# A change to a kernel

A Trainium2 kernel in Tile for eight cores. Each change is traced through the code before it is run; then its result is given, and at the end why.

## The inputs

From the reference program:

~~~python
kernel_name = 'mk_vit_tower_d1_tok_img1024_r4_2910c6'
~~~

The reference program's inputs, by name, type and shape, before any split over the cores:

~~~text
x: bfloat16 [32, 512, 256, 4]
L0_tok_weight: bfloat16 [256, 4]
L0_tok_weighted_sum: bfloat16 [256, 256]
L0_attn_Wq: bfloat16 [256, 256]
L0_attn_bq: bfloat16 [256]
L0_attn_Wk: bfloat16 [256, 256]
L0_attn_bk: bfloat16 [256]
L0_attn_Wv: bfloat16 [256, 256]
L0_attn_bv: bfloat16 [256]
L0_attn_Wo: bfloat16 [256, 256]
L0_attn_bo: bfloat16 [256]
L0_attn_Wpk: bfloat16 [256, 256]
L0_attn_bpk: bfloat16 [256]
L0_attn_Wpq: bfloat16 [256, 256]
L0_attn_bpq: bfloat16 [256]
L0_attn_rel_emb: bfloat16 [128, 256]
L0_attn_ln_g: bfloat16 [256]
L0_attn_ln_b: bfloat16 [256]
L0_ffn_router_w: bfloat16 [256, 8]
L0_ffn_router_b: bfloat16 [8]
L0_ffn_w1: bfloat16 [8, 256, 1024]
L0_ffn_b1: bfloat16 [8, 1024]
L0_ffn_w2: bfloat16 [8, 1024, 256]
L0_ffn_b2: bfloat16 [8, 256]
~~~

## The kernel

This version passes the check below. Parts that the changes do not touch are left out, as marked.

~~~python
import math
import numpy as np
import ml_dtypes
import concourse.bass as bass
from concourse.kernels.custom_comms import mesh
from concourse import mybir
F32 = mybir.dt.float32
BF = mybir.dt.bfloat16
U32 = mybir.dt.uint32
ALU = mybir.AluOpType
ACTF = mybir.ActivationFunctionType
AX = mybir.AxisListType
NPBF = ml_dtypes.bfloat16
GROUP = [list(range(8))]
def input_shard_spec():
    return {
        "x": (("core_a", "core_b", "hbm"), None, None, None),
        "L0_ffn_w1": (("core_a", "core_b", "hbm"), None, None),
        "L0_ffn_b1": (("core_a", "core_b", "hbm"), None),
        "L0_ffn_w2": (("core_a", "core_b", "hbm"), None, None),
        "L0_ffn_b2": (("core_a", "core_b", "hbm"), None),
    }
def _bucket(r):
    a = abs(r)
    if a <= 32:
        b = r
    else:
        b = (math.ceil(math.log(a / 32) / math.log(127 / 32) * 31 - 1e-5) + 32) * (1 if r > 0 else -1)
    return min(127, max(0, b + 64))
# ... lines 30 to 54 left out
def rstd(nc, t):
    nc.scalar.activation(out=t[:], in_=t[:], func=ACTF.Ln)
    nc.scalar.activation(out=t[:], in_=t[:], func=ACTF.Exp, scale=-0.5)
class K:
    pass
def load_consts(tc, k, pool, sp):
# ... lines 61 to 64 left out
    for group, where in (({"ident": ident}, pool), (early, sp), (cs, pool)):
        w = sum(v.shape[1] for v in group.values())
        t = where.tile([128, w], BF, name="c_" + next(iter(group)))
# ... lines 68 to 75 left out
    k.idf = pool.tile([128, 128], F32, name="c_idf")
    nc.gpsimd.tensor_copy(k.idf[:], k.ident)
def load_weights(tc, k, ins, pool):
    nc = tc.nc
    for n in ("Wq", "Wk", "Wv", "Wo", "Wpk", "Wpq"):
        t = pool.tile([128, 2, 256], BF, name="w_" + n)
        nc.gpsimd.dma_start(out=t[:], in_=ins["L0_attn_" + n][:, :].rearrange("(a p) f -> p a f", p=128))
        setattr(k, n, t)
def setup_tables(tc, k, ins, keep, sp):
    nc = tc.nc
    V = nc.vector
    if True:
        pp = k.pp
        rel = sp.tile([128, 256], BF, name="rel")
        nc.scalar.dma_start(out=rel[:], in_=ins["L0_attn_rel_emb"][:, :])
        bc = {}
        for n in ("ln_g", "ln_b", "bpk", "bpq"):
            t = sp.tile([128, 256], BF, name="bc_" + n)
            nc.scalar.dma_start(out=t[:], in_=ins["L0_attn_" + n][:].partition_broadcast(128))
            bc[n] = t
        st = sp.tile([128, 6], F32, name="st")
        mv = sp.tile([128, 2], F32, name="mv")
        V.bn_stats(out=st[:], in_=rel[:])
        V.bn_aggr(out=mv[:], in_=st[:])
        rs = sp.tile([128, 1], F32, name="rs")
        V.tensor_scalar(out=rs[:], in0=mv[:, 1:2], scalar1=1e-5, scalar2=None, op0=ALU.add)
        rstd(nc, rs)
        re0 = sp.tile([128, 256], F32, name="re0")
        V.tensor_scalar(out=re0[:], in0=rel[:], scalar1=mv[:, 0:1], scalar2=rs[:], op0=ALU.subtract, op1=ALU.mult)
        V.tensor_tensor(out=re0[:], in0=re0[:], in1=bc["ln_g"][:], op=ALU.mult)
        re = sp.tile([128, 256], BF, name="re")
        V.tensor_tensor(out=re[:], in0=re0[:], in1=bc["ln_b"][:], op=ALU.add)
        yield
        pt = pp.tile([128, 4, 256], BF, name="pt", tag="sm")
        for a in range(2):
            nc.tensor.transpose(pt[:, 0, a * 128:(a + 1) * 128], re[:, a * 128:(a + 1) * 128], k.ident)
        reT = sp.tile([128, 256], BF, name="reT")
        V.tensor_copy(reT[:], pt[:, 0, :])
        P = {}
        for n in ("pk", "pq"):
            yield
            ps = pp.tile([128, 256], F32, name="ps_" + n, tag="sm")
            W = k.Wpk if n == "pk" else k.Wpq
            for a in range(2):
                nc.tensor.matmul(ps[:], reT[:, a * 128:(a + 1) * 128], W[:, a, :], start=(a == 0), stop=(a == 1))
            t = sp.tile([128, 256], BF, name="t_" + n)
            V.tensor_tensor(out=t[:], in0=ps[:], in1=bc["b" + n][:], op=ALU.add)
            P[n] = t
        k.tabX = nc.dram_tensor("tabX", [256, 512], BF)
        k.tabY = nc.dram_tensor("tabY", [16, 32, 512], BF)
        zr = sp.tile([128, 16, 136], BF, name="zr")
# ... lines 127 to 130 left out
        k.pds = [[nc.dram_tensor(f"pd{i}_{t}", [4, 128, 512], BF) for t in range(4)] for i in range(3)]
        dpk = sp.tile([128, 2], F32, name="dpk")
        for n, g, dram in (("pk", k.gx, k.tabX), ("pq", k.gy, k.tabY)):
            for a in range(2):
                yield
                ps = pp.tile([128, 512], F32, name="ps_tab", tag="sm")
                nc.tensor.matmul(ps[:], P[n][:, a * 128:(a + 1) * 128], g[:], start=True, stop=True)
                t = sp.tile([128, 512], BF, name="t_tab", bufs=2)
# ... lines 139 to 145 left out
        cols = sp.tile([128, 2, 3, 8], BF, name="cols")
        yield
        ps2 = pp.tile([128, 2, 2], F32, name="ps2", tag="sm")
        for a in range(2):
            nc.tensor.matmul(ps2[:, a, :], P["pq"][:, a * 128:(a + 1) * 128], k.e2, start=True, stop=True)
        pq2 = sp.tile([128, 2, 2], F32, name="pq2")
# ... lines 152 to 156 left out
        k.WqE = keep.tile([128, 2, 16, 32], BF, name="WqE")
        k.WkE = keep.tile([128, 2, 16, 32], BF, name="WkE")
# ... lines 159 to 161 left out
        for W, E, lo, hi in ((k.Wq, k.WqE, 0, 1), (k.Wk, k.WkE, 1, 3)):
# ... lines 163 to 165 left out
            wT = sp.tile([128, 2, 256], BF, name="wT" + nm)
            yield
            pt = pp.tile([128, 4, 256], BF, name="pt", tag="sm")
# ... lines 169 to 173 left out
            pe = pp.tile([128, 2, 16, 3], F32, name="pe", tag="sm")
# ... lines 175 to 181 left out
        bcol = sp.tile([128, 2, 2], BF, name="bcol")
# ... lines 183 to 185 left out
        pd = pp.tile([1, 3, 16, 4], F32, name="pd", tag="sm")
# ... lines 187 to 195 left out
        brow = sp.tile([128, 16, 4, 32], F32, name="brow")
        nc.scalar.dma_start(out=brow[0:96:32].rearrange("v h r d -> v (h r d)"), in_=bc0[:, :])
        brb = sp.tile([1, 2, 256], BF, name="brb")
# ... lines 199 to 206 left out
        bd = nc.dram_tensor("bext_rows", [48, 128], F32)
        nc.sync.dma_start(out=bd[:, :].rearrange("(v a) b -> v (a b)", v=3), in_=brow[0:96:32].rearrange("v h r d -> v (h r d)"))
        k.bext = keep.tile([128, 48], F32, name="bext")
        brt = sp.tile([48, 128], F32, name="brt")
# ... lines 211 to 215 left out
        pb = pp.tile([128, 48], F32, name="pb", tag="sm")
        nc.tensor.transpose(pb[:], brt[:], k.idf[0:48, 0:48])
        V.tensor_copy(k.bext[:], pb[:])
        k.rowm = keep.tile([128, 2], F32, name="rowm")
# ... lines 220 to 222 left out
        k.ksc = keep.tile([128, 2], F32, name="ksc")
# ... lines 224 to 228 left out
        k.WoP = keep.tile([128, 8, 256], BF, name="WoP")
        for b in range(4):
            nc.sync.dma_start(out=k.WoP[32 * b:32 * b + 32, :, :], in_=ins["L0_attn_Wo"][:, :].rearrange("(i r) o -> r i o", r=32))
        bvb = sp.tile([128, 2, 2], BF, name="bvb")
# ... lines 233 to 235 left out
        po = pp.tile([128, 2], F32, name="po", tag="sm")
# ... lines 237 to 239 left out
        k.bo2 = keep.tile([128, 2], F32, name="bo2")
        V.tensor_tensor(out=k.bo2[:], in0=po[:], in1=bvb[:, 1, :], op=ALU.add)
# ... lines 242 to 244 left out
def put_values(nc, k, t, pv):
    src = pv[:].rearrange("p u (i o d) -> p u i o d", o=2, d=16)
    dst = k.Va[:, t:t + 2, :, :].rearrange("p u (i o) r -> p u i o r", o=2)
    for o in range(2):
        nc.scalar.copy(dst[:, :, :, o, 16 * o:16 * o + 16], src[:, :, :, o, :])
def tok_stage(tc, k, ins, sp, side):
    nc = tc.nc
    V = nc.vector
    T = nc.tensor
    pp = k.pp
    wd = sp.tile([128, 2, 4], F32, name="wd")
    V.tensor_copy(wd[:], k.wdb[:])
    wsT = sp.tile([128, 2, 256], BF, name="wsT")
# ... lines 258 to 260 left out
    def trans(c, n):
        if n == 0:
            xts[c] = sp.tile([128, 2, 4, 512], BF, name="xT", bufs=2)
        i, d = n // 4, n % 4
        if d % 2 == 0:
            pxs[c] = pp.tile([128, 1024], BF, name="px", bufs=2)
# ... lines 267 to 276 left out
    def mix(c, u):
        a, d = u // 4, u % 4
        cs = slice(c * 512, (c + 1) * 512)
        ph = pp.tile([128, 512], F32, name="ph", bufs=3)
        for i in range(2):
            T.matmul(ph[:], wsT[:, i, a * 128:(a + 1) * 128], xts[c][:, i, d, :], start=(i == 0), stop=(i == 1))
        if d == 0:
            nc.scalar.activation(out=k.hT[:, a, cs], in_=ph[:], func=ACTF.Copy, scale=wd[:, a, 0:1])
        else:
            V.scalar_tensor_tensor(out=k.hT[:, a, cs], in0=ph[:], scalar=wd[:, a, d:d + 1], in1=k.hT[:, a, cs], op0=ALU.mult, op1=ALU.add)
    def norm(c):
        cs = slice(c * 512, (c + 1) * 512)
        hb = sp.tile([128, 2, 512], BF, name="hb", bufs=2)
        sq = sp.tile([128, 2, 512], BF, name="sq", bufs=2)
        pm = pp.tile([128, 512], F32, name="pm")
        p2 = pp.tile([128, 512], F32, name="p2", tag="p2")
# ... lines 293 to 298 left out
        ms = sp.tile([128, 512], F32, name="ms", bufs=2)
        m2 = sp.tile([128, 512], F32, name="m2", bufs=2)
        nc.scalar.copy(ms[:], pm[:])
        nc.scalar.activation(out=m2[:], in_=pm[:], func=ACTF.Square)
        V.scalar_tensor_tensor(out=m2[:], in0=p2[:], scalar=1e-5, in1=m2[:], op0=ALU.add, op1=ALU.subtract)
        rstd(nc, m2)
        for a in range(2):
            xc = sp.tile([128, 512], F32, name="xc", bufs=2)
            nc.gpsimd.tensor_tensor(out=xc[:], in0=k.hT[:, a, cs], in1=ms[:], op=ALU.subtract)
            V.tensor_tensor(out=k.xh[:, a, cs], in0=xc[:], in1=m2[:], op=ALU.mult)
    def values(c, t):
        pv = pp.tile([128, 2, 256], F32, name="pv", tag="p2")
        for u in range(2):
            for a in range(2):
                o = c * 512 + (t + u) * 128
                T.matmul(pv[:, u, :], k.xh[:, a, o:o + 128], k.Wv[:, a, :], start=(a == 0), stop=(a == 1), skip_group_check=True)
        put_values(nc, k, c * 4 + t, pv)
    with tc.manual_schedule(engines={mybir.EngineType.PE}):
        pw = pp.tile([128, 1024], BF, name="px", bufs=2)
# ... lines 318 to 337 left out
def attention(tc, k, mode="plain", flag=None):
    nc = tc.nc
    V = nc.vector
    T = nc.tensor
# ... lines 342 to 344 left out
    with tc.sbuf_pool(name="atts", bufs=1) as sp, tc.psum_pool(name="attp", bufs=1) as pp:
        def project(W, h):
            p = pp.tile([128, 512], F32, name="prep")
            for a in range(2):
                for b in range(4):
                    T.matmul(p[32 * b:32 * b + 32, :], W[:, a, h, :], k.xh[:, a, b * 512:(b + 1) * 512], start=(a == 0), stop=(a == 1), skip_group_check=True)
            return p
        def prep_q(h, st):
            pq = project(k.WqE, h)
            st.qs = sp.tile([128, 512], BF, name="qs", bufs=4)
            nc.scalar.activation(out=st.qs[:], in_=pq[:], func=ACTF.Identity, bias=k.bext[:, h:h + 1])
            if mode == "shift":
                for b in range(4):
                    nc.sync.dma_start(out=st.qs[32 * b + 19:32 * b + 21, :], in_=k.mq[h, :, b, :])
            dram = qd[h]
            nc.sync.dma_start(out=dram[:, :, :].rearrange("r b t -> b r t"), in_=st.qs[:])
            k.later.append(lambda: spread_q(h, st))
        def spread_q(h, st):
            rep = sp.tile([128, 4, 512], BF, name="rep", bufs=2)
            a0 = qd[h][:, :, :]
            nc.sync.dma_start(out=rep[:].rearrange("p b t -> p (b t)"), in_=bass.AP(tensor=a0.tensor, offset=0, ap=[[0, 8], [2048, 16], [1, 2048]]))
            st.Qd = sp.tile([128, 4, 512], BF, name="dgq", bufs=3)
            m = k.rmask
            mb = bass.AP(tensor=m.tensor, offset=m.offset, ap=[list(m.ap[0]), [0, 64], [1, 8]])
            for b in range(4):
                eng = V if h == 0 and b > 0 else nc.gpsimd
                eng.tensor_tensor(out=st.Qd[:, b, :].rearrange("p (g r) -> p g r", r=8), in0=rep[:, b, :].rearrange("p (g r) -> p g r", r=8), in1=mb, op=ALU.mult)
        def prep_k(h, st):
            pk = project(k.WkE, h)
            st.KR = sp.tile([128, 512], BF, name="KR", bufs=4)
            st.KL = sp.tile([128, 256], BF, name="KL", bufs=4)
            V.tensor_scalar(out=st.KR[:], in0=pk[:], scalar1=k.ksc[:, 0:1], scalar2=k.bext[:, 16 + h:17 + h], op0=ALU.mult, op1=ALU.add)
            V.tensor_scalar(out=st.KL[:], in0=pk[:, 256:512], scalar1=k.ksc[:, 1:2], scalar2=k.bext[:, 32 + h:33 + h], op0=ALU.mult, op1=ALU.add)
            st.Y = sp.tile([128, 4, 4, 384], BF, name="Y", bufs=3)
        def tables(h):
            st = K()
            st.h = h
            st.TY = sp.tile([128, 377], BF, name="TY", bufs=3)
            a0 = k.tabY[:, :, :]
            nc.sync.dma_start(out=st.TY[:], in_=bass.AP(tensor=a0.tensor, offset=h * 32 * 512, ap=[[0, 4], [512, 32], [1, 377]]))
            st.WX = sp.tile([128, 504], BF, name="WX", bufs=3)
            a0 = k.tabX[:, :]
            nc.sync.dma_start(out=st.WX[:], in_=bass.AP(tensor=a0.tensor, offset=h * 16 * 512, ap=[[1, 8], [512, 16], [1, 504]]))
            return st
        def pfast(st, kt):
            st.ysb = sp.tile([128, 4, 377], BF, name="ysb", bufs=3)
            tiles = {}
            if kt % 2:
                py = pp.tile([128, 2, 512], F32, name="py")
                tiles = {0: py[:, 0, 0:377], 1: py[:, 1, 0:377]}
            for b in range(4):
                if b not in tiles:
                    tiles[b] = pp.tile([128, 4, 128], F32, name=f"ps{b}")[:].rearrange("p a b -> p (a b)")[:, 0:377]
# ... lines 398 to 406 left out
        def pstage(st, kt, bp):
            if bp == 0:
                st.ysb = sp.tile([128, 4, 377], BF, name="ysb", bufs=3)
            py = pp.tile([128, 2, 512], F32, name="py")
            for i in range(2):
                b = 2 * bp + i
                T.matmul(py[:, i, 0:377], st.KR[32 * b:32 * b + 32, kt * 128:(kt + 1) * 128], st.TY[32 * b:32 * b + 32, :], start=True, stop=True)
            V.tensor_copy(st.ysb[:, 2 * bp:2 * bp + 2, :], py[:, :, 0:377])
            if bp == 1:
                pstore(st, kt)
        def pstore(st, kt):
            if True:
                dram = k.pds[st.h % 3][kt]
                nc.sync.dma_start(out=dram[:, :, 0:377].rearrange("b k v -> k b v"), in_=st.ysb[:])
                flush()
                j0, j1 = (128 if kt == 0 else 0), (256 if kt == 3 else 384)
                a0 = dram[:, :, :]
                k.later.append(lambda: nc.sync.dma_start(out=st.Y[:, kt, :, j0:j1], in_=bass.AP(tensor=a0.tensor, offset=127 + j0, ap=[[511, 128], [65536, 4], [1, j1 - j0]])))
        def flush():
            todo, k.later = k.later, []
            for f in todo:
                f()
# ... lines 429 to 434 left out
        def qk(st, c, banks, late):
            for i in range(4):
                for b in range(4):
                    if ((b + c) % 4 == 0) != late:
                        continue
                    if i == 0:
                        banks[b] = pp.tile([128, 4, 128], F32, name=f"ps{b}")
                    kt, qt = groups[(b + c) % 4][2][i]
                    rows = slice(32 * b, 32 * b + 32)
                    lhsT = st.KL[rows, kt * 128 - 256:kt * 128 - 128] if qt < kt - 1 else st.KR[rows, kt * 128:(kt + 1) * 128]
                    T.matmul(banks[b][:, i, :], lhsT, st.qs[rows, qt * 128:(qt + 1) * 128], start=(i == 0), stop=True, skip_group_check=True)
        def bias(st, c, banks, mid):
            probs = [None] * 4
            kw = dict(start=False, stop=True, skip_group_check=True)
            for j in (1, 2, 0, 3):
# ... lines 450 to 467 left out
                pr = sp.tile([128, 4, 128], BF, name="pr", bufs=10)
# ... lines 469 to 471 left out
        def row_max(st):
            mc = sp.tile([128, 16], F32, name="mc", bufs=2)
            for b in range(4):
                mt = pp.tile([128, 4, 128], F32, name="cx")
# ... lines 476 to 478 left out
            mh = sp.tile([128, 2, 16], BF, name="mh", bufs=2)
# ... lines 480 to 482 left out
            mp = pp.tile([32, 128], BF, name="prep")
            T.transpose(mp[:], mh[:].rearrange("p i c -> p (i c)"), k.ident)
            mr = sp.tile([32, 128], BF, name="mr", bufs=2)
            V.tensor_copy(mr[:], mp[:])
            nc.sync.dma_start(out=k.mq[st.h, :, :, :].rearrange("i b (t q) -> (i b t) q", q=128), in_=mr[:])
        def ctx(st, c, probs):
            if mode == "max":
                if c == 3:
                    row_max(st)
                return
            if c == 0:
                st.cx = pp.tile([128, 512], F32, name="cx")
            for i in range(4):
                for b in range(4):
                    kt, qt = groups[(b + c) % 4][2][i]
                    T.matmul(st.cx[32 * b:32 * b + 32, qt * 128:(qt + 1) * 128], k.Va[:, b * 4 + kt, st.h, :], probs[b][:, i, :], start=(c == 0 and i == 0), stop=True, skip_group_check=True)
            if c == 3:
                cx = st.cx
                sh = sp.tile([128, 512], F32, name="sh", bufs=2)
                odd = st.h % 2
                V.stream_shuffle(out=sh[:], in_=cx[:], mask=shufs[odd])
                if mode == "plain":
                    k.later.append(lambda: nc.sync.dma_start(out=k.chk[:, st.h, :], in_=sh[0:128:32, :]))
                ls = sp.tile([128, 512], F32, name="ls", bufs=2)
                nc.scalar.activation(out=ls[:], in_=sh[:], func=ACTF.Ln)
                nc.scalar.activation(out=ls[:], in_=ls[:], func=ACTF.Exp, scale=-1.0)
                i = st.h // 2
                if odd:
                    cb = sp.tile([128, 512], BF, name="cb", bufs=2)
                    V.scalar_tensor_tensor(out=cb[:], in0=cx[:], scalar=k.rowm[:, 1:2], in1=ls[:], op0=ALU.mult, op1=ALU.mult)
                    eng = V if i == 7 else nc.gpsimd
                    eng.tensor_tensor(out=k.cn[:, i, :], in0=k.cn[:, i, :], in1=cb[:], op=ALU.add)
                else:
                    V.scalar_tensor_tensor(out=k.cn[:, i, :], in0=cx[:], scalar=k.rowm[:, 0:1], in1=ls[:], op0=ALU.mult, op1=ALU.mult)
        with tc.manual_schedule(engines={mybir.EngineType.PE, mybir.EngineType.SP}):
# ... lines 518 to 528 left out
            for t in (0, 2) if mode == "plain" else ():
                pv = pp.tile([128, 2, 256], F32, name="prep")
# ... lines 531 to 536 left out
            def pnext():
                if not todo:
                    flush()
                else:
                    h, kt, bp = todo.pop(0)
                    pstage(sts[h], kt, bp)
            prev = None
            for h in range(16):
                st = sts[h]
                if mode == "max":
                    st.mx = sp.tile([128, 4, 512], F32, name="mx", bufs=2)
                    nc.gpsimd.memset(st.mx[:], -3.0e38)
                for c in range(4):
                    banks = {}
                    qk(st, c, banks, False)
                    pnext()
                    def mid():
                        qk(st, c, banks, True)
                        pnext()
                    probs = bias(st, c, banks, mid)
                    if h == 0:
                        pnext()
# ... lines 559 to 561 left out
                    if h + 2 < 16:
# ... lines 563 to 565 left out
                        if c == 1:
                            prep_q(h + 2, sts[h + 2])
                    if mode == "plain" and c == 2 and 4 <= h < 12:
                        split(nc, k, (h - 4) // 4, (h - 4) % 4)
            ctx(*prev)
            flush()
            if mode != "max":
                return out_proj(tc, k, pp, flag and (lambda: flag(tc, k, pp, sp)))
def split(nc, k, a, b):
    cs = slice(b * 512, (b + 1) * 512)
    G = nc.gpsimd
    G.tensor_scalar(out=k.hT[:, a, cs], in0=k.hT[:, a, cs], scalar1=k.bo2[:, a:a + 1], scalar2=None, op0=ALU.add)
    G.tensor_copy(k.hi[:, a, cs], k.hT[:, a, cs])
    G.tensor_tensor(out=k.lo[:, a, cs], in0=k.hT[:, a, cs], in1=k.hi[:, a, cs], op=ALU.subtract)
def out_proj(tc, k, pp, flag):
    nc = tc.nc
    T = nc.tensor
    kw = dict(stop=True, skip_group_check=True)
    py = None
    pss = {}
    for jj in range(2):
        if jj:
            py = pp.tile([128, 2, 512], F32, name="py")
            pss[1] = [pp.tile([128, 512], F32, name="prep")[:], py[:, 0, :], py[:, 1, :], pp.tile([128, 512], F32, name="cx")[:]]
            pss[1] = [p.rearrange("p (u d) -> p u d", u=2) for p in pss[1]]
        else:
            pss[0] = [pp.tile([128, 4, 128], F32, name=f"ps{b}")[:].rearrange("p (u a) q -> p u (a q)", u=2) for b in range(4)]
    def residual(jj):
        for b in range(4):
            for u in range(2):
                o = 512 * b + 128 * (2 * jj + u)
                for a in range(2):
                    for i, x in enumerate((k.hi, k.lo)):
                        T.matmul(pss[jj][b][:, u, a * 128:(a + 1) * 128], x[:, a, o:o + 128], k.ident, start=(u == 0 and a == 0 and i == 0), **kw)
    def project(jj, pairs):
        for i in pairs:
            for u in range(2):
                o = 128 * (2 * jj + u)
                for b in range(4):
                    T.matmul(pss[jj][b][:, u, :], k.cn[32 * b:32 * b + 32, i, o:o + 128], k.WoP[32 * b:32 * b + 32, i, :], start=False, **kw)
    residual(0)
    project(0, range(8))
    residual(1)
    project(1, range(8))
    result = flag() if flag else None
    for b in range(4):
        nc.vector.tensor_copy(k.h32[:, 0:2, b, :], pss[0][b])
        nc.scalar.copy(k.ht[:, 0:2, b, :], pss[0][b])
    for b in range(4):
        if b < 2:
            nc.vector.tensor_copy(k.h32[:, 2:4, b, :], pss[1][b])
        else:
            nc.scalar.copy(k.h32[:, 2:4, b, :], pss[1][b])
    return result
def unsafe(tc, k, pp, sp):
    nc = tc.nc
    V = nc.vector
    junk = sp.tile([128, 256], BF, name="chkj")
    cnt = sp.tile([128, 2], BF, name="chkc")
    c = k.chk[:].rearrange("p h t -> p (h t)")
    with nc.allow_low_precision(reason="integers up to 256"):
        V.tensor_scalar(out=junk[:], in0=c, scalar1=2.0 ** -60, scalar2=0.0, op0=ALU.is_ge, op1=ALU.add, accum_out=cnt[:, 0:1])
        V.tensor_scalar(out=junk[:], in0=c, scalar1=2.0 ** 60, scalar2=0.0, op0=ALU.is_le, op1=ALU.add, accum_out=cnt[:, 1:2])
    pf = pp.tile([128, 512], F32, name="ps0")
    for i in range(2):
        nc.tensor.matmul(pf[:, 0:1], k.ones, cnt[:, i:i + 1], start=(i == 0), stop=(i == 1))
    flag = sp.tile([128, 1], U32, name="flag")
    V.tensor_scalar(out=flag[:], in0=pf[:, 0:1], scalar1=65535.5, scalar2=None, op0=ALU.is_ge)
    return nc.values_load(flag[0:1, 0:1], min_val=0, max_val=1)
def front(tc, ins, k, keep, tail=None):
    nc = tc.nc
    nc.scalar.preload_act_table_set("natural_log_exp_and_others")
    k.ht = keep.tile([128, 4, 4, 256], BF, name="ht")
    with tc.sbuf_pool(name="mid", bufs=1) as mid:
        k.hT = mid.tile([128, 2, 2048], F32, name="hT")
        k.h32 = k.hT[:].rearrange("p a (j b d) -> p (a j) b d", j=2, d=256)
        k.xh = mid.tile([128, 2, 2048], BF, name="xh")
        k.Va = mid.tile([128, 16, 16, 32], BF, name="Va")
        k.cn = mid.tile([128, 8, 512], BF, name="cn")
        k.hi = mid.tile([128, 2, 2048], BF, name="hi")
        k.lo = mid.tile([128, 2, 2048], BF, name="lo")
        k.tl = mid.tile([128, 4, 4, 256], BF, name="tl")
        k.bn = mid.tile([128, 16, 6], F32, name="bn")
        k.chk = mid.tile([128, 16, 16], F32, name="chk")
        k.qd = [nc.dram_tensor(f"qd{h}", [32, 4, 512], BF) for h in range(16)]
        k.mq = nc.dram_tensor("mq", [16, 2, 4, 512], BF)
        with tc.sbuf_pool(name="pres", bufs=1) as sp, tc.psum_pool(name="pre", bufs=1) as k.pp:
            consts = load_consts(tc, k, keep, sp)
            next(consts)
            k.wsr = sp.tile([128, 2, 256], BF, name="wsr")
            nc.scalar.dma_start(out=k.wsr[:], in_=ins["L0_tok_weighted_sum"][:, :].rearrange("(a p) i -> p a i", p=128))
            k.wdb = sp.tile([128, 2, 4], BF, name="wdb")
            nc.scalar.dma_start(out=k.wdb[:], in_=ins["L0_tok_weight"][:, :].rearrange("(a p) d -> p a d", p=128))
            k.xs = []
            for c in range(4):
                xt = sp.tile([128, 4, 256, 4], BF, name="xt", bufs=4)
                nc.sync.dma_start(out=xt[:], in_=ins["x"][c, :, :, :].rearrange("(t p) i d -> p t i d", p=128))
                k.xs.append(xt)
                if c == 0:
                    for _ in consts:
                        pass
            load_weights(tc, k, ins, keep)
            nc.gpsimd.memset(k.Va[:], 1.0)
            tok_stage(tc, k, ins, sp, setup_tables(tc, k, ins, mid, sp))
        load_ffn(tc, k, ins, keep)
        bad = attention(tc, k, flag=unsafe)
        with tc.If(bad):
            attention(tc, k, "max")
            attention(tc, k, "shift")
        tail()
def load_ffn(tc, k, ins, keep):
    nc = tc.nc
    k.w1 = keep.tile([128, 2, 1024], BF, name="w1")
    nc.gpsimd.dma_start(out=k.w1[:], in_=ins["L0_ffn_w1"][0, :, :].rearrange("(a p) f -> p a f", p=128))
    k.w2 = keep.tile([128, 8, 256], BF, name="w2")
    nc.gpsimd.dma_start(out=k.w2[:], in_=ins["L0_ffn_w2"][0, :, :].rearrange("(a p) f -> p a f", p=128))
    b1 = keep.tile([128, 8], BF, name="b1b")
    nc.gpsimd.dma_start(out=b1[:], in_=ins["L0_ffn_b1"][0, :].rearrange("(a p) -> p a", p=128))
    k.b1 = keep.tile([128, 8], F32, name="b1")
    nc.gpsimd.tensor_copy(k.b1[:], b1[:])
    k.b2 = keep.tile([128, 256], BF, name="b2")
    nc.gpsimd.dma_start(out=k.b2[:], in_=ins["L0_ffn_b2"][0, :].partition_broadcast(128))
    k.rwb = keep.tile([128, 2, 8], BF, name="rwb")
    nc.gpsimd.dma_start(out=k.rwb[:], in_=ins["L0_ffn_router_w"][:, :].rearrange("(a p) e -> p a e", p=128))
    k.rb = keep.tile([128, 8], BF, name="rb")
    nc.gpsimd.dma_start(out=k.rb[:], in_=ins["L0_ffn_router_b"][:].partition_broadcast(128))
def bc(ap, dims):
    return bass.AP(tensor=ap.tensor, offset=ap.offset, ap=[list(ap.ap[0])] + dims)
def parts3(nc, sp, src, n):
    g = [sp.tile([128, n], BF, name=f"g{i}") for i in range(3)]
    r1 = sp.tile([128, n], F32, name="r1")
    nc.gpsimd.tensor_copy(g[0][:], src)
    nc.gpsimd.tensor_tensor(out=r1[:], in0=src, in1=g[0][:], op=ALU.subtract)
    nc.gpsimd.tensor_copy(g[1][:], r1[:])
    nc.gpsimd.tensor_tensor(out=g[2][:], in0=r1[:], in1=g[1][:], op=ALU.subtract)
    return g
def slots_short(tc, k, sp, pp, v, ix, w, sl):
    nc = tc.nc
    V = nc.vector
    N = v.shape[1]
    T = 7
    thr = sp.tile([128, T], F32, name="sthr")
    lo = sp.tile([128, 1], F32, name="slo")
    base_t = sp.tile([128, T], F32, name="sbt")
    cmp = sp.tile([128, T, N], BF, name="scmp")
    cnt = sp.tile([128, T], F32, name="scnt")
    nj = sp.tile([128, T], F32, name="snj")
    ns = sp.tile([128, 1], F32, name="sns")
    V.memset(lo[:], 0.0)
    step = 0.125
    V.tensor_scalar(out=thr[:], in0=k.iota[:, 1:T + 1], scalar1=step, scalar2=None, op0=ALU.mult)
    g = parts3(nc, sp, v[:], N)
    cf = sp.tile([128, N], BF, name="cf")
    for it in range(7):
        V.tensor_tensor(out=cmp[:], in0=bc(v[:], [[0, T], [1, N]]), in1=bc(thr[:], [[1, T], [0, N]]), op=ALU.is_ge)
        if it < 6:
            V.tensor_scalar(out=base_t[:], in0=k.iota[:, 1:T + 1], scalar1=step / 8, scalar2=lo[:], op0=ALU.mult, op1=ALU.add)
        pc = pp.tile([128, T, N], F32, name="pcs", tag="sm")
        nc.tensor.matmul(pc[:], k.ones, cmp[:], start=True, stop=True)
        if it < 3:
            V.max_index(out=ix[:, 8 * it:8 * it + 8], in_max=v[:, 8 * it:8 * it + 8], in_values=w[it])
        V.tensor_reduce(out=cnt[:], in_=pc[:], axis=AX.X, op=ALU.add)
        V.tensor_scalar(out=nj[:], in0=cnt[:], scalar1=511.5, scalar2=0.0, op0=ALU.is_ge, op1=ALU.add, accum_out=ns[:])
        if it < 6:
            V.scalar_tensor_tensor(out=thr[:], in0=bc(ns[:], [[0, T]]), scalar=step, in1=base_t[:], op0=ALU.mult, op1=ALU.add)
        V.scalar_tensor_tensor(out=lo[:], in0=ns[:], scalar=step, in1=lo[:], op0=ALU.mult, op1=ALU.add)
        step /= 8
    m = sp.tile([128, N], F32, name="sm_")
    rc = sp.tile([128, 2], BF, name="src")
    with nc.allow_low_precision(reason="integers up to 24"):
        V.tensor_scalar(out=m[:], in0=v[:], scalar1=lo[:], scalar2=0.0, op0=ALU.is_ge, op1=ALU.add, accum_out=rc[:, 0:1])
    V.tensor_scalar(out=rc[:, 1:2], in0=m[:, N - 1:N], scalar1=1024.0, scalar2=None, op0=ALU.mult)
    pb = pp.tile([128, 2], F32, name="spb", tag="sm")
# ... lines 739 to 741 left out
    flag = sp.tile([128, 1], U32, name="sflag")
    pos = sp.tile([128, N], F32, name="spos")
    V.scalar_tensor_tensor(out=pos[:], in0=k.iota[:, 0:N], scalar=pb[:, 0:1], in1=m[:], op0=ALU.add, op1=ALU.mult)
    V.scalar_tensor_tensor(out=pos[:], in0=m[:], scalar=-1.0, in1=pos[:], op0=ALU.add, op1=ALU.add)
    bq = sp.tile([128, 3, N], F32, name="sbq")
    V.tensor_tensor(out=bq[:], in0=bc(pos[:], [[0, 3], [1, N]]), in1=bc(k.cut, [[1, 3], [0, N]]), op=ALU.is_ge)
    V.tensor_tensor(out=bq[:, 0, :], in0=bq[:, 0, :], in1=bq[:, 1, :], op=ALU.add)
    bqb = sp.tile([128, N], BF, name="sbqb")
    V.tensor_tensor(out=bqb[:], in0=bq[:, 0, :], in1=bq[:, 2, :], op=ALU.add)
    abb = sp.tile([128, N], BF, name="sabb")
    V.scalar_tensor_tensor(out=abb[:], in0=bqb[:], scalar=-128.0, in1=pos[:], op0=ALU.mult, op1=ALU.add)
    V.tensor_scalar(out=flag[:], in0=pb[:, 1:2], scalar1=512.0, scalar2=None, op0=ALU.not_equal)
    nc.gpsimd.tensor_copy(cf[:], ix[:])
    ohB = sp.tile([128, N, 4], BF, name="sohB")
    V.tensor_tensor(out=ohB[:], in0=bc(k.iota, [[0, N], [1, 4]]), in1=bc(bqb[:], [[1, N], [0, 4]]), op=ALU.is_equal)
    R = sp.tile([128, N, 5, 4], BF, name="sR")
    for i, x in enumerate((bc(cf[:], [[1, N], [0, 4]]), bc(k.part, [[0, N], [1, 4]]), bc(g[0][:], [[1, N], [0, 4]]), bc(g[1][:], [[1, N], [0, 4]]), bc(g[2][:], [[1, N], [0, 4]]))):
        nc.gpsimd.tensor_tensor(out=R[:, :, i, :], in0=ohB[:], in1=x, op=ALU.mult)
    pg = pp.tile([128, 20], F32, name="spg", tag="sm")
    for c in range(0, N, 8):
        oh = sp.tile([128, 8, 128], BF, name="soh", bufs=2)
        V.tensor_tensor(out=oh[:], in0=bc(k.iota, [[0, 8], [1, 128]]), in1=bc(abb[:, c:c + 8], [[1, 8], [0, 128]]), op=ALU.is_equal)
# ... lines 764 to 767 left out
def slots_long(tc, k, pp, s, sl):
    nc = tc.nc
    V = nc.vector
    with tc.sbuf_pool(name="longs", bufs=1) as sp:
        T = 7
        lo = sp.tile([128, 1], F32, name="lo")
        V.memset(lo[:], 0.0)
        thr = sp.tile([128, T], F32, name="thr")
        base_t = sp.tile([128, T], F32, name="base_t")
        cnt = sp.tile([128, T], BF, name="cnt")
        junk = sp.tile([128, T, 128], BF, name="junk", tag="ohA", bufs=2)
        ns = sp.tile([128, 1], F32, name="ns")
        nj = sp.tile([128, T], F32, name="nj")
        half = sp.tile([128, 128], BF, name="half")
        nc.gpsimd.memset(half[:], -0.5)
        off = sp.tile([128, T], BF, name="off")
# ... lines 784 to 786 left out
        V.tensor_scalar(out=thr[:], in0=k.iota[:, 1:T + 1], scalar1=step, scalar2=None, op0=ALU.mult)
        for it in range(10):
            if it >= 8:
                V.tensor_scalar(out=thr[:], in0=k.iota[:, 1:T + 1], scalar1=step, scalar2=lo[:], op0=ALU.mult, op1=ALU.add)
            with nc.allow_low_precision(reason="integers up to 128"):
                for j in range(4):
                    V.tensor_scalar(out=junk[:, j, :], in0=s, scalar1=thr[:, j:j + 1], scalar2=0.0, op0=ALU.is_ge, op1=ALU.add, accum_out=cnt[:, j:j + 1])
                for j in range(4, T):
                    nc.scalar.activation(out=junk[:, j, :], in_=s, func=ACTF.Sign, bias=thr[:, j:j + 1], scale=-1.0, accum_out=cnt[:, j:j + 1])
            if it < 7:
                V.tensor_scalar(out=base_t[:], in0=k.iota[:, 1:T + 1], scalar1=step / 8, scalar2=lo[:], op0=ALU.mult, op1=ALU.add)
            pc = pp.tile([128, T], F32, name="pc", tag="sm")
            nc.tensor.matmul(pc[:], k.ones, off[:], start=True, stop=True, skip_group_check=True)
            nc.tensor.matmul(pc[:, 0:4], k.ones, cnt[:, 0:4], start=False, stop=True, skip_group_check=True)
            nc.tensor.matmul(pc[:, 4:T], half[:], cnt[:, 4:T], start=False, stop=True, skip_group_check=True)
            V.tensor_scalar(out=nj[:], in0=pc[:], scalar1=511.5, scalar2=0.0, op0=ALU.is_ge, op1=ALU.add, accum_out=ns[:])
            if it < 7:
                V.scalar_tensor_tensor(out=thr[:], in0=bc(ns[:], [[0, T]]), scalar=step, in1=base_t[:], op0=ALU.mult, op1=ALU.add)
            V.scalar_tensor_tensor(out=lo[:], in0=ns[:], scalar=step, in1=lo[:], op0=ALU.mult, op1=ALU.add)
            step /= 8
        m = sp.tile([128, 128], F32, name="m")
        V.tensor_scalar(out=m[:], in0=s, scalar1=lo[:], scalar2=None, op0=ALU.is_ge)
        inc = sp.tile([128, 128], F32, name="inc")
        V.tensor_tensor_scan(out=inc[:], data0=k.ones, data1=m[:], initial=0.0, op0=ALU.mult, op1=ALU.add)
        rc = sp.tile([128, 1], BF, name="rc")
        V.tensor_copy(rc[:], inc[:, 127:128])
        pb = pp.tile([128, 1], F32, name="pbase", tag="sm")
        nc.tensor.matmul(pb[:], k.ltri, rc[:], start=True, stop=True)
        base = sp.tile([128, 1], F32, name="base")
        V.tensor_copy(base[:], pb[:])
        pos = sp.tile([128, 128], F32, name="pos")
        V.scalar_tensor_tensor(out=pos[:], in0=inc[:], scalar=base[:], in1=m[:], op0=ALU.add, op1=ALU.mult)
        V.tensor_scalar(out=pos[:], in0=pos[:], scalar1=-1.0, scalar2=None, op0=ALU.add)
        bq = sp.tile([128, 3, 128], F32, name="bq")
        for i in range(3):
            V.tensor_scalar(out=bq[:, i, :], in0=pos[:], scalar1=128.0 * (i + 1) - 0.5, scalar2=None, op0=ALU.is_ge)
        V.tensor_tensor(out=bq[:, 0, :], in0=bq[:, 0, :], in1=bq[:, 1, :], op=ALU.add)
        bqb = sp.tile([128, 128], BF, name="bqb")
        V.tensor_tensor(out=bqb[:], in0=bq[:, 0, :], in1=bq[:, 2, :], op=ALU.add)
        ab = sp.tile([128, 128], F32, name="ab")
        V.scalar_tensor_tensor(out=ab[:], in0=bqb[:], scalar=-128.0, in1=pos[:], op0=ALU.mult, op1=ALU.add)
        abb = sp.tile([128, 128], BF, name="abb")
        V.tensor_scalar(out=abb[:], in0=ab[:], scalar1=200.0, scalar2=None, op0=ALU.min)
        ohB = sp.tile([128, 128, 4], BF, name="ohB")
        V.tensor_tensor(out=ohB[:], in0=bc(k.iota, [[0, 128], [1, 4]]), in1=bc(bqb[:], [[1, 128], [0, 4]]), op=ALU.is_equal)
        g = parts3(nc, sp, s, 128)
        R = sp.tile([128, 128, 5, 4], BF, name="R")
        for i, v in enumerate((bc(k.iota, [[1, 128], [0, 4]]), bc(k.part, [[0, 128], [1, 4]]), bc(g[0][:], [[1, 128], [0, 4]]), bc(g[1][:], [[1, 128], [0, 4]]), bc(g[2][:], [[1, 128], [0, 4]]))):
            V.tensor_tensor(out=R[:, :, i, :], in0=ohB[:], in1=v, op=ALU.mult)
        pg = pp.tile([128, 5, 4], F32, name="pg", tag="sm")
        for c in range(0, 128, 8):
            ohA = sp.tile([128, 8, 128], BF, name="ohA", bufs=2)
# ... lines 839 to 842 left out
def post(tc, ins, outs, k):
    nc = tc.nc
    V = nc.vector
    out2 = outs[0][:, :, :].rearrange("b s d -> (b s) d")
    outv = out2.rearrange("(r b j p) d -> j p r b d", r=8, b=4, j=4)
    with tc.sbuf_pool(name="posts", bufs=1) as sp, tc.psum_pool(name="postp", bufs=1) as pp:
        pS = pp.tile([128, 8], F32, name="pS", tag="sm")
        for a in range(2):
            nc.tensor.matmul(pS[:], k.mean, k.rwb[:, a, :], start=(a == 0), stop=(a == 1))
        rwf = sp.tile([128, 2, 8], F32, name="rwf")
        rwc = sp.tile([128, 2, 16], BF, name="rwc")
# ... lines 854 to 856 left out
        V.tensor_tensor(out=rwc[:, :, 8:16], in0=rwf[:], in1=rwc[:, :, 0:8], op=ALU.subtract)
        pl = pp.tile([128, 16, 16], F32, name="pl")
        def gather(j):
            eh = sp.tile([128, 8, 4, 256], BF, name="eh", bufs=2)
            mesh.tile_mesh_allgather_device(tc, eh[:].rearrange("p r b d -> p r (b d)"), k.ht[:, j, :, :].rearrange("p b d -> p (b d)"), "R P F -> S P R F", replica_groups=GROUP)
            for r in range(8):
                nc.sync.dma_start(out=outv[j, :, r, :, :], in_=eh[:, r, :, :])
        def logits(j, bp):
            pt = pp.tile([128, 2, 4, 128], BF, name="pt", bufs=2)
            for i in range(2):
                for a in range(2):
                    for n, x in enumerate((k.ht, k.tl)):
                        nc.tensor.transpose(pt[:, i, 2 * n + a, :], x[:, j, 2 * bp + i, a * 128:(a + 1) * 128], k.ident)
            tT = sp.tile([128, 2, 4, 128], BF, name="tT", bufs=3)
            if bp == 0:
                nc.scalar.copy(tT[:], pt[:])
            else:
                V.tensor_copy(tT[:], pt[:])
            for i in range(2):
                t = 4 * (2 * bp + i) + j
                for a in range(2):
                    nc.tensor.matmul(pl[:, t, :], tT[:, i, a, :], rwc[:, a, :], start=(a == 0), stop=True, skip_group_check=True)
                    nc.tensor.matmul(pl[:, t, 0:8], tT[:, i, 2 + a, :], rwc[:, a, 0:8], start=False, stop=True, skip_group_check=True)
        gather(0)
        for j in (0, 1):
            for b in range(4):
                nc.gpsimd.tensor_tensor(out=k.tl[:, j, b, :], in0=k.h32[:, j, b, :], in1=k.ht[:, j, b, :], op=ALU.subtract)
        for b in range(4):
            nc.scalar.copy(k.ht[:, 2:4, b, :], k.h32[:, 2:4, b, :])
            V.tensor_tensor(out=k.tl[:, 2:4, b, :], in0=k.h32[:, 2:4, b, :], in1=k.ht[:, 2:4, b, :], op=ALU.subtract)
        for j in range(4):
            for b in range(4):
                V.bn_stats(out=k.bn[:, 4 * b + j, :], in_=k.h32[:, j, b, :])
        for j in range(4):
            for bp in range(2):
                logits(j, bp)
        lg = sp.tile([128, 16, 16], F32, name="lg")
        V.tensor_copy(lg[:], pl[:])
        mv = sp.tile([128, 16, 2], F32, name="mvh")
        for t in range(16):
            V.bn_aggr(out=mv[:, t, :], in_=k.bn[:, t, :])
        rs = sp.tile([128, 16], F32, name="rs2")
        V.tensor_scalar(out=rs[:], in0=mv[:, :, 1], scalar1=1e-5, scalar2=None, op0=ALU.add)
        rstd(nc, rs)
        z = sp.tile([128, 16, 8], F32, name="z")
        V.tensor_tensor(out=z[:], in0=lg[:, :, 0:8], in1=lg[:, :, 8:16], op=ALU.add)
        V.tensor_tensor(out=z[:], in0=z[:], in1=bc(rs[:], [[1, 16], [0, 8]]), op=ALU.mult)
        V.tensor_tensor(out=z[:], in0=z[:], in1=bc(k.rb[:], [[0, 16], [1, 8]]), op=ALU.add)
        mx = sp.tile([128, 16], F32, name="mx")
        V.tensor_reduce(out=mx[:], in_=z[:], axis=AX.X, op=ALU.max)
        V.tensor_tensor(out=z[:], in0=z[:], in1=bc(mx[:], [[1, 16], [0, 8]]), op=ALU.subtract)
        ez = sp.tile([128, 16, 8], F32, name="ez")
        nc.scalar.activation(out=ez[:], in_=z[:], func=ACTF.Exp)
        V.tensor_reduce(out=mx[:], in_=ez[:], axis=AX.X, op=ALU.add)
        V.reciprocal(out=mx[:], in_=mx[:])
        sc = sp.tile([128, 8, 16], F32, name="sc")
        V.tensor_tensor(out=sc[:].rearrange("p e t -> p t e"), in0=ez[:], in1=bc(mx[:], [[1, 16], [0, 8]]), op=ALU.mult)
        scx = sp.tile([128, 8, 16], F32, name="scx")
        mesh.tile_mesh_alltoall_device(tc, scx[:], sc[:], replica_groups=GROUP)
        for j in range(1, 4):
            gather(j)
        s = scx[:].rearrange("p r t -> p (r t)")
        N = 24
        v = sp.tile([128, N], F32, name="v")
        ix = sp.tile([128, N], U32, name="ix")
        w = [s] + [sp.tile([128, 128], F32, name=f"rest{i}")[:] for i in range(2)]
# ... lines 923 to 926 left out
        sl = sp.tile([128, 5, 4], F32, name="sl")
        bad = slots_short(tc, k, sp, pp, v, ix, w, sl)
        with tc.If(bad):
            slots_long(tc, k, pp, s, sl)
        idf = sp.tile([128, 4], F32, name="idf")
        V.scalar_tensor_tensor(out=idf[:], in0=sl[:, 0, :], scalar=128.0, in1=sl[:, 1, :], op0=ALU.mult, op1=ALU.add)
        pay = sp.tile([128, 1032], BF, name="pay")
        idu = pay[:, 1024:1032].bitcast(U32)
        V.tensor_copy(idu, idf[:])
        G = sp.tile([128, 4], F32, name="G")
        V.tensor_tensor(out=G[:], in0=sl[:, 3, :], in1=sl[:, 4, :], op=ALU.add)
        V.tensor_tensor(out=G[:], in0=G[:], in1=sl[:, 2, :], op=ALU.add)
        xT = sp.tile([128, 2, 512], BF, name="xT2")
        for j in range(4):
            xg = sp.tile([128, 256], BF, name="xg", bufs=4)
            nc.gpsimd.indirect_dma_start(out=xg[:], out_offset=None, in_=out2, in_offset=bass.IndirectOffsetOnAxis(ap=idu[:, j:j + 1], axis=0))
            st = sp.tile([128, 6], F32, name="st2", bufs=2)
            mv = sp.tile([128, 2], F32, name="mv2", bufs=2)
            V.bn_stats(out=st[:], in_=xg[:])
            V.bn_aggr(out=mv[:], in_=st[:])
            r = sp.tile([128, 1], F32, name="r2", bufs=2)
            V.tensor_scalar(out=r[:], in0=mv[:, 1:2], scalar1=1e-5, scalar2=None, op0=ALU.add)
            rstd(nc, r)
            xn = sp.tile([128, 256], BF, name="xn", bufs=2)
            V.tensor_scalar(out=xn[:], in0=xg[:], scalar1=mv[:, 0:1], scalar2=r[:], op0=ALU.subtract, op1=ALU.mult)
            px = pp.tile([128, 2, 128], BF, name="px", bufs=2)
# ... lines 953 to 955 left out
        h1 = sp.tile([128, 8, 512], BF, name="h1")
        for f in range(8):
            ph = pp.tile([128, 512], F32, name="ph", bufs=2)
            for a in range(2):
                nc.tensor.matmul(ph[:], k.w1[:, a, f * 128:(f + 1) * 128], xT[:, a, :], start=(a == 0), stop=(a == 1))
            if f % 2 == 0:
                nc.scalar.activation(out=h1[:, f, :], in_=ph[:], func=ACTF.Relu, bias=k.b1[:, f:f + 1])
            else:
                V.tensor_scalar(out=h1[:, f, :], in0=ph[:], scalar1=k.b1[:, f:f + 1], scalar2=0.0, op0=ALU.add, op1=ALU.max)
        for j in range(4):
            po = pp.tile([128, 256], F32, name="po", tag="pt", bufs=2)
            for f in range(8):
                nc.tensor.matmul(po[:], h1[:, f, j * 128:(j + 1) * 128], k.w2[:, f, :], start=(f == 0), stop=(f == 7))
            eo = sp.tile([128, 256], F32, name="eo", bufs=2)
            V.tensor_tensor(out=eo[:], in0=po[:], in1=k.b2[:], op=ALU.add)
            V.tensor_scalar(out=pay[:, j * 256:(j + 1) * 256], in0=eo[:], scalar1=G[:, j:j + 1], scalar2=None, op0=ALU.mult)
        every = sp.tile([128, 8, 1032], BF, name="every")
        mesh.tile_mesh_allgather_device(tc, every[:], pay[:], "R P F -> S P R F", replica_groups=GROUP)
        for e in range(8):
            ide = every[:, e, 1024:1032].bitcast(U32)
            group = []
            for j in range(4):
                d = nc.gpsimd.indirect_dma_start(out=out2, out_offset=bass.IndirectOffsetOnAxis(ap=ide[:, j:j + 1], axis=0), in_=every[:, e, j * 256:(j + 1) * 256], in_offset=None, compute_op=ALU.add)
                for g in group:
                    tc.declare_no_dep(d.ins, g.ins, reason="the tokens of one expert are distinct")
                group.append(d)
def kernel(tc, ins, outs):
    with tc.sbuf_pool(name="keep", bufs=1) as keep:
        k = K()
        front(tc, ins, k, keep, lambda: post(tc, ins, outs, k))
~~~

## The check

Each version is built for the chip and then run in the instruction-level simulator with its race detector on. The run must end, and the outputs must be finite and agree with the reference within bounds. A version can fail by a data race, a semaphore race, a deadlock, NaN or inf, wrong values, a read of memory that it has not written, or a refusal by the build. The simulator fills memory that was never written with NaN and refuses most reads of bytes that still belong to an earlier tile. Tile gives a tile its slot at its first write; tiles of one tag take their slots in the order in which the code first writes them, while other ready work may be reordered; a deadlock over slots is found when the kernel is built. The race detector takes semaphore waits and drains, with what follows from them, as order. Queue order serves between TensorE's matmuls and transposes, except in the row-tile case below; on another engine it does not order a compute instruction's write after an earlier compute instruction's read, whatever the distance. It also counts as data races, when nothing orders them, two engines on one PSUM bank and 32-partition quadrant, reads included; two matmuls from different row tiles of one tiling mode into one bank and quadrant; and two Pool instructions in which different Q7 cores both read or both write the same 16 partitions, the cores being counted from each operand's start partition. A wait on an engine's compute instruction covers its earlier compute instructions. Most reads of SBUF or PSUM bytes last written under another tensor's name are refused, padding included.

## Change 1, to the kernel above

~~~diff
--- before.py
+++ after.py
@@ -570,7 +570,7 @@
             ctx(*prev)
             flush()
             if mode != "max":
-                return out_proj(tc, k, pp, flag and (lambda: flag(tc, k, pp, sp)))
+                return out_proj(tc, k, pp, flag and (lambda py: flag(tc, k, py, sp)))
 def split(nc, k, a, b):
     cs = slice(b * 512, (b + 1) * 512)
     G = nc.gpsimd
@@ -581,11 +581,10 @@
     nc = tc.nc
     T = nc.tensor
     kw = dict(stop=True, skip_group_check=True)
-    py = None
+    py = pp.tile([128, 2, 512], F32, name="py")
     pss = {}
     for jj in range(2):
         if jj:
-            py = pp.tile([128, 2, 512], F32, name="py")
             pss[1] = [pp.tile([128, 512], F32, name="prep")[:], py[:, 0, :], py[:, 1, :], pp.tile([128, 512], F32, name="cx")[:]]
             pss[1] = [p.rearrange("p (u d) -> p u d", u=2) for p in pss[1]]
         else:
@@ -605,9 +604,9 @@
                     T.matmul(pss[jj][b][:, u, :], k.cn[32 * b:32 * b + 32, i, o:o + 128], k.WoP[32 * b:32 * b + 32, i, :], start=False, **kw)
     residual(0)
     project(0, range(8))
+    flagged = flag(py) if flag else None
     residual(1)
     project(1, range(8))
-    result = flag() if flag else None
     for b in range(4):
         nc.vector.tensor_copy(k.h32[:, 0:2, b, :], pss[0][b])
         nc.scalar.copy(k.ht[:, 0:2, b, :], pss[0][b])
@@ -616,8 +615,8 @@
             nc.vector.tensor_copy(k.h32[:, 2:4, b, :], pss[1][b])
         else:
             nc.scalar.copy(k.h32[:, 2:4, b, :], pss[1][b])
-    return result
-def unsafe(tc, k, pp, sp):
+    return nc.values_load(flagged[0:1, 0:1], min_val=0, max_val=1) if flag else None
+def unsafe(tc, k, py, sp):
     nc = tc.nc
     V = nc.vector
     junk = sp.tile([128, 256], BF, name="chkj")
@@ -626,12 +625,12 @@
     with nc.allow_low_precision(reason="integers up to 256"):
         V.tensor_scalar(out=junk[:], in0=c, scalar1=2.0 ** -60, scalar2=0.0, op0=ALU.is_ge, op1=ALU.add, accum_out=cnt[:, 0:1])
         V.tensor_scalar(out=junk[:], in0=c, scalar1=2.0 ** 60, scalar2=0.0, op0=ALU.is_le, op1=ALU.add, accum_out=cnt[:, 1:2])
-    pf = pp.tile([128, 512], F32, name="ps0")
+    pf = py[:, 1, 0:1]
     for i in range(2):
-        nc.tensor.matmul(pf[:, 0:1], k.ones, cnt[:, i:i + 1], start=(i == 0), stop=(i == 1))
+        nc.tensor.matmul(pf, k.ones, cnt[:, i:i + 1], start=(i == 0), stop=(i == 1))
     flag = sp.tile([128, 1], U32, name="flag")
-    V.tensor_scalar(out=flag[:], in0=pf[:, 0:1], scalar1=65535.5, scalar2=None, op0=ALU.is_ge)
-    return nc.values_load(flag[0:1, 0:1], min_val=0, max_val=1)
+    V.tensor_scalar(out=flag[:], in0=pf, scalar1=65535.5, scalar2=None, op0=ALU.is_lt)
+    return flag
 def front(tc, ins, k, keep, tail=None):
     nc = tc.nc
     nc.scalar.preload_act_table_set("natural_log_exp_and_others")
@@ -642,8 +641,8 @@
         k.xh = mid.tile([128, 2, 2048], BF, name="xh")
         k.Va = mid.tile([128, 16, 16, 32], BF, name="Va")
         k.cn = mid.tile([128, 8, 512], BF, name="cn")
-        k.hi = mid.tile([128, 2, 2048], BF, name="hi")
-        k.lo = mid.tile([128, 2, 2048], BF, name="lo")
+        k.hl = mid.tile([128, 2, 2, 2048], BF, name="hl")
+        k.hi, k.lo = k.hl[:, 0, :, :], k.hl[:, 1, :, :]
         k.tl = mid.tile([128, 4, 4, 256], BF, name="tl")
         k.bn = mid.tile([128, 16, 6], F32, name="bn")
         k.chk = mid.tile([128, 16, 16], F32, name="chk")
@@ -856,11 +855,15 @@
         V.tensor_copy(rwc[:, :, 0:8], rwf[:])
         V.tensor_tensor(out=rwc[:, :, 8:16], in0=rwf[:], in1=rwc[:, :, 0:8], op=ALU.subtract)
         pl = pp.tile([128, 16, 16], F32, name="pl")
-        def gather(j):
-            eh = sp.tile([128, 8, 4, 256], BF, name="eh", bufs=2)
-            mesh.tile_mesh_allgather_device(tc, eh[:].rearrange("p r b d -> p r (b d)"), k.ht[:, j, :, :].rearrange("p b d -> p (b d)"), "R P F -> S P R F", replica_groups=GROUP)
-            for r in range(8):
-                nc.sync.dma_start(out=outv[j, :, r, :, :], in_=eh[:, r, :, :])
+        bufs = [sp.tile([128, 8, 4, 256], BF, name=f"eh{i}")[:] for i in range(2)]
+        bufs.append(k.Va[:].rearrange("p a h r -> p (a h r)").rearrange("p (r b d) -> p r b d", r=8, b=4))
+        bufs.append(k.hl[:].rearrange("p i a t -> p (i a t)").rearrange("p (r b d) -> p r b d", r=8, b=4))
+        def gather(jj):
+            outs_ = [bufs[j].rearrange("p r b d -> p r (b d)") for j in jj]
+            with tc.collective(replica_groups=GROUP, shared_outs=outs_, sems=len(jj), stream="h") as cc:
+                incs = [cc.remote_dma_broadcast_einops(o, k.ht[:, j, :, :].rearrange("p b d -> p (b d)"), remote_sem=r, repeat="R P F -> S P R F") for j, o, r in zip(jj, outs_, cc.sems)]
+                for o, r, i in zip(outs_, cc.sems, incs):
+                    cc.wait_inc(r, i, acquire=[o])
         def logits(j, bp):
             pt = pp.tile([128, 2, 4, 128], BF, name="pt", bufs=2)
             for i in range(2):
@@ -877,7 +880,7 @@
                 for a in range(2):
                     nc.tensor.matmul(pl[:, t, :], tT[:, i, a, :], rwc[:, a, :], start=(a == 0), stop=True, skip_group_check=True)
                     nc.tensor.matmul(pl[:, t, 0:8], tT[:, i, 2 + a, :], rwc[:, a, 0:8], start=False, stop=True, skip_group_check=True)
-        gather(0)
+        gather(range(4))
         for j in (0, 1):
             for b in range(4):
                 nc.gpsimd.tensor_tensor(out=k.tl[:, j, b, :], in0=k.h32[:, j, b, :], in1=k.ht[:, j, b, :], op=ALU.subtract)
@@ -912,9 +915,13 @@
         sc = sp.tile([128, 8, 16], F32, name="sc")
         V.tensor_tensor(out=sc[:].rearrange("p e t -> p t e"), in0=ez[:], in1=bc(mx[:], [[1, 16], [0, 8]]), op=ALU.mult)
         scx = sp.tile([128, 8, 16], F32, name="scx")
-        mesh.tile_mesh_alltoall_device(tc, scx[:], sc[:], replica_groups=GROUP)
-        for j in range(1, 4):
-            gather(j)
+        mesh.tile_mesh_alltoall_device(tc, scx[:], sc[:], replica_groups=GROUP, stream="s")
+        seen = nc.dram_tensor("seen", [128, 4], F32)
+        with tc.manual_schedule(engines={mybir.EngineType.SP}):
+            nc.sync.dma_start(out=seen[:, :], in_=scx[:, 0, 0:4])
+            for j in range(4):
+                for r in range(8):
+                    nc.sync.dma_start(out=outv[j, :, r, :, :], in_=bufs[j][:, r, :, :])
         s = scx[:].rearrange("p r t -> p (r t)")
         N = 24
         v = sp.tile([128, N], F32, name="v")
~~~

### Trace

1. The hunks, in order.
 - `attention`: the flag lambda now takes `py`.
 - `out_proj`: `py` (tag "py", two PSUM banks) is created before the loop. `flag(py)` moves between `project(0)` and `residual(1)`, and `values_load` moves to the end.
 - `unsafe`: the count goes to `py[:, 1, 0:1]` in place of a "ps0" tile, `is_ge` becomes `is_lt`, and the tile is returned.
 - `front`: `hi` and `lo` become halves of one tile `hl` [128,2,2,2048] BF.
 - `gather`: four destinations (`eh0`, `eh1`, `Va`, `hl`), one `tc.collective` with four semaphores on stream "h", sources `k.ht[:, j]`. The stores leave it.
 - The call `gather(0)` becomes `gather(range(4))`, at the same place.
 - After the all-to-all (stream "s"): a DRAM tensor `seen`, one DMA into it, and 32 output stores in fixed SP order.

2. `py` in `out_proj`. Does the early creation take a slot too soon? A slot comes with the first write, and that write is now the flag matmul into `py[:, 1, 0:1]`. Earlier "py" tiles belong to `pstage`/`pfast`, whose matmuls precede `out_proj` in the code. The printed `pstage` reader is `V.tensor_copy(st.ysb...)`, which does not depend on `out_proj`, so no cycle appears in the printed lines.

3. Bank sharing in `py[:, 1, :]`. The flag group writes column 0 with `start` at i=0 and `stop` at i=1, then VectorE reads it. `pss[1][2]` is the same bank; `residual(1)` at b=2 opens it with `start=(u == 0 and a == 0 and i == 0)`. By the Trainium skill's PSUM page, a first matmul clears the written-bits of the whole bank on the 32-partition quadrants that it writes, here all four, so the residual starts fresh: first column block overwritten, the others overwrite where bits are clear. Could that write meet the VectorE read? Both use one tile, `py`, and Tile tracks the write after the read by bank, so the matmul waits for `V.tensor_scalar(out=flag[:], in0=pf...)`. Bank 0 of `py` is not touched by the flag.

4. Does the flag wait on something that waits on it? `cnt` comes from `k.chk`, filled by DMAs deferred in `k.later`. `flush()` stands before `out_proj`, so all 16 heads' stores are issued. PE stalls at the flag matmul until VectorE finishes two scans; VectorE needs nothing from `residual(1)`. This closes.

5. The polarity. `chk` holds 16·16 = 256 values per partition, 32768 in all, so two counts give 65536 when every sum is in range. Formerly `is_ge 65535.5` made `bad` 1 for safe inputs and the slow path ran; now `is_lt` makes it 0 and the plain result stands. For NaN both comparisons count nothing, the sum falls, and the flag becomes 1. The new sense agrees with the name `unsafe`. In "shift" mode `flag` is None and both conditional expressions yield None.

6. `hl`. `k.hi` is now an AP [128,2,2048]; `k.hi[:, a, cs]` in `split` and `x[:, a, o:o + 128]` in `residual` keep their shapes. Bytes are unchanged: 2·2·2048·2 = 16 KiB. `split` runs at h=4..11, c=2: 8 calls, a = 0 and 1, b = 0..3, so all of `hl` is written before `residual(0)`.

7. Destination sizes. `Va` is 16·16·32 = 8192 elements, `hl` 2·2·2048 = 8192, `eh` 8·4·256 = 8192; all match. `eh0` and `eh1` replace two slots of one tag, so space is the same. Could a peer write `Va` or `hl` while this core's attention still reads them? They are named in `shared_outs`, and a collective's ready signals tell the peers; Tile knows `Va` and `hl` as tiles with readers. The collective's body is not printed, and the last readers (`ctx`, `residual(1)`) precede it in the trace. No fault is shown.

8. Sources. `k.ht` is [128,4,4,256] in pool `keep`. Who writes `ht[:, j]` before the new call?
 - `out_proj`: `nc.scalar.copy(k.ht[:, 0:2, b, :], pss[0][b])` for b = 0..3 covers j = 0 and 1.
 - The second loop writes `k.h32[:, 2:4, b, :]` only, never `ht`.
 - `post`: `nc.scalar.copy(k.ht[:, 2:4, b, :], k.h32[:, 2:4, b, :])` covers j = 2 and 3, but it stands after `gather(range(4))` and after the `tl` loop.

9. Running the gather by trips. j=0 reads `ht[:, 0]`, written. j=1 reads `ht[:, 1]`, written. j=2 reads `ht[:, 2]`: 4·256 BF elements per partition that no printed line has written. j=3 is the same. Formerly only `gather(0)` stood here; `gather(2)` and `gather(3)` came after the all-to-all, well after the copies.

10. Can scheduling repair the order? Tile takes dependencies in trace order: the remote broadcast reads `ht[:, 2]`, then ScalarE writes it, which makes a write that waits for the read. The copy is therefore ordered behind the send, not before it. That removes a race and fixes the wrong order on every schedule. Does the slow path write `ht[:, 2:4]`? `attention(tc, k, "shift")` ends in the same `out_proj`, with the same two writes. Of the omitted lines, those inside `post` before the call (854 to 856) sit among the `rwf`/`rwc` set-up; they are not seen, and no printed line points to `ht` there.

11. What the bytes hold. `ht` lies in `keep`, the outermost pool, open for the whole kernel, so no earlier tile's data is there by any printed line; the bytes are never-written memory, NaN in the simulator. If the DMA were let through, `bufs[2]` and `bufs[3]` would carry them into `outv`, so non-finite output would be the later symptom of the same read.

12. The stores. `seen` takes [128,4] from `scx[:, 0, 0:4]`, F32 to F32, a plain SP copy. Each of the 32 stores reads `bufs[j][:, r]`, acquired by `cc.wait_inc(r, i, acquire=[o])`. The later `indirect_dma_start` reads of `out2` depend on those stores through Tile. The logits still read `ht` after the ScalarE copies. Nothing further is found.

13. Weighing. The certain fault is the broadcast of `ht[:, 2]` and `ht[:, 3]` before their only visible writer; it is met at the first collective on every core. NaN in the output is the neighbouring possibility, should the simulator merely move the filled bytes. The forecast is failure by a read of memory never written.

Verdict before the run: it reads memory that it has not written, or goes out of bounds (chance of passing: 4 in 100).

### Result

The version read memory that it had not written, or went out of bounds.

~~~text
concourse.bass_interp.WorkerFailure: Worker process crashed during simulation: 1 (exit code 1), 2 (exit code 1), 3 (exit code 1), 4 (exit code 1), 5 (exit code 1), 7 (exit code 1), 8 (exit code 1)
Worker 1 raised RuntimeError: Attempt to read data for sbuf tensor ht_98 (id: 6) accessed memory that's uninitialized
(The other workers' errors are in this exception's `raised`, and on stderr.)
~~~

## Trying a fix

Steps 8 to 10 found this fault. The tensor `ht_98` of worker 1's message is `k.ht`, and the uninitialized bytes are slices 2 and 3, sent by `gather(range(4))`. A repair must write both before the send; moving their existing copies ahead of it does so.

~~~diff
--- before.py
+++ after.py
@@ -881,4 +881,6 @@
                     nc.tensor.matmul(pl[:, t, :], tT[:, i, a, :], rwc[:, a, :], start=(a == 0), stop=True, skip_group_check=True)
                     nc.tensor.matmul(pl[:, t, 0:8], tT[:, i, 2 + a, :], rwc[:, a, 0:8], start=False, stop=True, skip_group_check=True)
+        for b in range(4):
+            nc.scalar.copy(k.ht[:, 2:4, b, :], k.h32[:, 2:4, b, :])
         gather(range(4))
         for j in (0, 1):
@@ -886,5 +888,4 @@
                 nc.gpsimd.tensor_tensor(out=k.tl[:, j, b, :], in0=k.h32[:, j, b, :], in1=k.ht[:, j, b, :], op=ALU.subtract)
         for b in range(4):
-            nc.scalar.copy(k.ht[:, 2:4, b, :], k.h32[:, 2:4, b, :])
             V.tensor_tensor(out=k.tl[:, 2:4, b, :], in0=k.h32[:, 2:4, b, :], in1=k.ht[:, 2:4, b, :], op=ALU.subtract)
         for j in range(4):
~~~

All four slices of `k.ht` now have a writer before the collective, so each send waits for its copies. The `tl` subtractions still follow them, and nothing rewrites `k.ht` afterwards. No tile, byte or semaphore is added. What remains is what the early stop may have hidden: peers writing into `Va` and `hl`, two collective streams, the fixed SP order, and the newly chosen plain path. The printed lines show no fault in these, so a pass is likelier than not. Chance of passing: 80 in 100.

The patched version passed the check.

The run confirms that copying slices 2 and 3 before the send is enough for the check; the patched version was not run on a chip. The patch cures the fault and keeps all of change 1: one collective, four destinations, the early flag. No other printed send reads a slice too early.

## Why change 1 failed

The check refuses most reads of bytes that no instruction has written, this broadcast's among them, and Tile orders a write that stands later in the code behind the read, so the later copy could not supply the broadcast. In the kernel before change 1, only `gather(0)` stood ahead of that copy; `gather(1)` to `gather(3)` came after the all-to-all. A chip would be harmed (not run): by the code, whatever those SBUF bytes held would be sent to all cores and stored into `outv` for two of the four j.

The trace in hindsight. The forecast was right, and by the real cause: steps 8 to 10 decided it. Two details are off. Step 10 calls lines 854 to 856 unseen, but line 856 is printed, as the context line `V.tensor_copy(rwc[:, :, 0:8], rwf[:])` of change 1; it does not write `ht`.

Step 7 says that the collective's body is not printed, but the `with tc.collective(...)` block, with its sends and its `cc.wait_inc` calls, is printed in change 1; only the inner working of `tc.collective`, on which the step partly rested for `Va` and `hl`, is not. Step 10 left open whether the lines left out of `post` write `ht`. The message settles the latter: nothing there filled all the bytes of `ht` that were read. The patched version keeps the same four destinations and the flag in `py`, so the simulator accepts both; that settles nothing about the chip.

To carry over. When a send is widened from one slice to several and left at its old place, check for every slice that its writer stands earlier in the code than the send; Tile orders a later write after the read.
